# A change to a kernel

A Trainium2 kernel in Tile for eight cores. Each change is traced through the code before it is run; then its result is given, and at the end why.

## The inputs

From the reference program:

~~~python
kernel_name = 'mk_cond_seq_d2_seqx_r2_e56039'
~~~

The reference program's inputs, by name, type and shape, before any split over the cores:

~~~text
x: bfloat16 [8, 1024, 512]
cond_1024: bfloat16 [8, 512]
L0_cond_Wqkv: bfloat16 [512, 1536]
L0_cond_bqkv: bfloat16 [1536]
L0_cond_Wproj: bfloat16 [512, 512]
L0_cond_bproj: bfloat16 [512]
L0_cond_W1: bfloat16 [512, 2048]
L0_cond_b1: bfloat16 [2048]
L0_cond_W2: bfloat16 [2048, 512]
L0_cond_b2: bfloat16 [512]
L0_cond_Wt: bfloat16 [512, 3072]
L0_cond_bt: bfloat16 [3072]
L0_cond_g1: bfloat16 [512]
L0_cond_be1: bfloat16 [512]
L0_cond_g2: bfloat16 [512]
L0_cond_be2: bfloat16 [512]
L1_cond_w_proj: bfloat16 [1024, 512]
L1_cond_b_proj: bfloat16 [1024]
L1_cond_rms_weight: bfloat16 [512]
~~~

## The kernel

This version passes the check below.

~~~python
from collections import deque
import concourse.bass as bass
from concourse import mybir
from concourse.masks import make_identity
BF = mybir.dt.bfloat16
F32 = mybir.dt.float32
ALU = mybir.AluOpType
ACT = mybir.ActivationFunctionType
AX = mybir.AxisListType
CHUNKS = [(0, 256), (256, 256), (512, 128), (640, 128), (768, 128), (896, 128)]
SPLIT = 33
MAGIC = 12582912.0
EPS_Q = 1e-5
def input_shard_spec():
    return {
        "x": (("core_a", "core_b", "hbm"), None, None),
        "cond_1024": (("core_a", "core_b", "hbm"), None),
    }
def kernel(tc, ins, outs):
    nc = tc.nc
    out = outs[0]
    g = lambda n: ins["L0_cond_" + n]
    l1 = lambda n: ins["L1_cond_" + n]
    x_d = ins["x"][0]
    c_d = ins["cond_1024"]
    PE, SC, DV = mybir.EngineType.PE, mybir.EngineType.Activation, mybir.EngineType.DVE
    from contextlib import ExitStack
    es = ExitStack()
    with es:
        P = es.enter_context(tc.sbuf_pool(name="const", bufs=1))
        w2b = es.enter_context(tc.sbuf_pool(name="work2", bufs=2))
        w1b = es.enter_context(tc.sbuf_pool(name="work1", bufs=1))
        sm = es.enter_context(tc.sbuf_pool(name="small", bufs=4))
        U = es.enter_context(tc.sbuf_pool(name="union", bufs=1))
        KB = 1024
        O_WT, O_WQKV, O_HT, O_XB, O_XN, O_WPJ, O_WL = 0, 24 * KB, 36 * KB, 44 * KB, 52 * KB, 56 * KB, 60 * KB
        O_WQ = 68 * KB
        O_PT = 70 * KB
        def pt_tile():
            return U.tile([128, 2, 512], BF, name="pt", tag="pt", bufs=10, offset=O_PT)
        ps_s = es.enter_context(tc.psum_pool(name="ps_s", bufs=3))
        ps_o = es.enter_context(tc.psum_pool(name="ps_o", bufs=1))
        ps_d = es.enter_context(tc.psum_pool(name="ps_d", bufs=1))
        def stile():
            return ps_s.tile([128, 2, 512], F32, name="s", tag="s")
        rowc = P.tile([4, 128], BF, name="rowc")
        rows = P.tile([44, 128], BF, name="rows")
        rows2 = P.tile([36, 128], BF, name="rows2")
        R = {}
        def ld_rows(eng, tile_, base, name, ap, off, n):
            eng.dma_start(
                out=tile_[off : off + n, :], in_=ap.rearrange("(a p) -> a p", p=128)
            )
            R[name] = base + off
        xb = U.tile([128, 8, 512], BF, name="xb", offset=O_XB)
        x_t = x_d.rearrange("(t p) f -> p t f", p=128)
        wt = U.tile([128, 4, 3072], BF, name="wt", offset=O_WT)
        wt_t = g("Wt").rearrange("(k p) n -> p k n", p=128)
        wqkv = U.tile([128, 4, 1536], BF, name="wqkv", offset=O_WQKV)
        wqkv_t = g("Wqkv").rearrange("(k p) n -> p k n", p=128)
        nc.sync.dma_start(out=xb[:, 0:2, :], in_=x_t[:, 0:2, :])
        ld_rows(nc.scalar, rowc, 0, "c", c_d[0], 0, 4)
        nc.sync.dma_start(out=xb[:, 2:4, :], in_=x_t[:, 2:4, :])
        ld_rows(nc.scalar, rows, 4, "bqkv", g("bqkv"), 32, 12)
        ld_rows(nc.scalar, rows, 4, "bt", g("bt"), 0, 24)
        nc.sync.dma_start(out=wt[:, :, 0:1024], in_=wt_t[:, :, 0:1024])
        def ld_qk(c0):
            for o in (c0, 512 + c0):
                nc.sync.dma_start(out=wqkv[:, :, o : o + 256], in_=wqkv_t[:, :, o : o + 256])
        ld_qk(0)
        nc.sync.dma_start(out=wqkv[:, :, 1024:1536], in_=wqkv_t[:, :, 1024:1536])
        nc.sync.dma_start(out=xb[:, 4:6, :], in_=x_t[:, 4:6, :])
        nc.sync.dma_start(out=xb[:, 6:8, :], in_=x_t[:, 6:8, :])
        ld_qk(256)
        ld_rows(nc.sync, rows2, 48, "g2", g("g2"), 0, 4)
        ld_rows(nc.sync, rows2, 48, "be2", g("be2"), 4, 4)
        ld_rows(nc.sync, rows2, 48, "b1", g("b1"), 8, 16)
        ld_rows(nc.sync, rows2, 48, "bp1", l1("b_proj"), 24, 8)
        ld_rows(nc.sync, rows2, 48, "rmsw", l1("rms_weight"), 32, 4)
        nc.sync.dma_start(out=wt[:, :, 1024:2048], in_=wt_t[:, :, 1024:2048])
        nc.sync.dma_start(out=wt[:, :, 2048:3072], in_=wt_t[:, :, 2048:3072])
        wpj = U.tile([128, 4, 512], BF, name="wpj", offset=O_WPJ)
        nc.sync.dma_start(out=wpj[:], in_=g("Wproj").rearrange("(k p) n -> p k n", p=128))
        bcs = P.tile([128, 5, 512], BF, name="bcs")
        for i, ap in enumerate(
            [g("bt")[1024:1536], g("bt")[2560:3072], g("bproj"), g("b2"), c_d[0]]
        ):
            nc.sync.dma_start(out=bcs[:, i, :], in_=ap[0:512].partition_broadcast(128))
        wl = U.tile([128, 8, 512], BF, name="wl", offset=O_WL)
        nc.sync.dma_start(out=wl[:], in_=l1("w_proj").rearrange("(a p) n -> p a n", p=128))
        w1 = P.tile([128, 4, 2048], BF, name="w1")
        nc.sync.dma_start(out=w1[:], in_=g("W1").rearrange("(k p) n -> p k n", p=128))
        w2 = P.tile([128, 16, 512], BF, name="w2")
        nc.sync.dma_start(out=w2[:], in_=g("W2").rearrange("(k p) n -> p k n", p=128))
        idb = P.tile([128, 128], BF, name="idb")
        make_identity(nc, idb[:])
        ld_rows(nc.gpsimd, rows, 4, "g1", g("g1"), 24, 4)
        ld_rows(nc.gpsimd, rows, 4, "be1", g("be1"), 28, 4)
        idf = P.tile([128, 128], F32, name="idf")
        mhalf = P.tile([128, 8], F32, name="mhalf")
        nc.vector.memset(mhalf[:], -0.5)
        onesf = P.tile([128, 128], F32, name="onesf")
        nc.vector.memset(onesf[:], 1.0)
        vaug = P.tile([128, 8, 16, 33], BF, name="vaug")
        nc.vector.memset(vaug[:, :, :, 32:33], 1.0)
        with tc.manual_schedule(engines={PE, SC, DV}):
            cols = P.tile([128, 48], F32, name="cols")
            cols2 = P.tile([128, 36], F32, name="cols2")
            warm = U.tile([128, 512], BF, name="warm", offset=O_WQ)
            nc.vector.memset(warm[:], 0.0)
            wps_ = stile()
            def warmup(n):
                for _ in range(n):
                    nc.tensor.matmul(wps_[:, 0, :], warm[:, 0:128], warm[:], start=True, stop=True)
            mv0 = sm.tile([128, 4, 2], F32, name="mv0")
            def bn0(t):
                st = sm.tile([128, 6], F32, name="st", tag="st")
                nc.vector.bn_stats(st[:], xb[:, t, :])
                nc.vector.bn_aggr(mv0[:, t, :], st[:])
            ve0 = sm.tile([128, 4], F32, name="ve0")
            rs0 = sm.tile([128, 4], F32, name="rs0")
            def pow0(o):
                nc.vector.tensor_scalar(
                    ve0[:, o : o + 2], mv0[:, o : o + 2, 1], 1e-5, None, op0=ALU.add
                )
                nc.gpsimd.tensor_tensor(
                    rs0[:, o : o + 2], ve0[:, o : o + 2], mhalf[:, 0:2], op=ALU.pow
                )
            warmup(6)
            bn0(0)
            bn0(1)
            pow0(0)
            tps = stile()
            rps = tps[:, 0, :].bitcast(BF)
            nc.tensor.transpose(rps[:, 0:4], rowc[:, :], idb[0:4, 0:4])
            bn0(2)
            nc.vector.tensor_copy(cols[:, 0:4], rps[:, 0:4])
            bn0(3)
            def col(n, i=0, m=1):
                r = R[n] + i
                return cols[:, r : r + m] if r < 48 else cols2[:, r - 48 : r - 48 + m]
            th = sm.tile([128, 4], F32, name="th")
            nc.scalar.activation(th[:], col("c", 0, 4), ACT.Tanh, scale=0.5)
            sc1 = sm.tile([128, 4], F32, name="sc1")
            nc.vector.tensor_scalar(sc1[:], th[:], 0.5, 0.5, op0=ALU.mult, op1=ALU.add)
            sc = P.tile([128, 4], BF, name="sc")
            nc.vector.tensor_tensor(sc[:], sc1[:], col("c", 0, 4), op=ALU.mult)
            scb = U.tile([128, 4, 128], BF, name="scb", offset=O_WQ + KB)
            pow0(2)
            warmup(2)
            nc.tensor.transpose(rps[:, 4:48], rows[:, :], idb[0:44, 0:44])
            warmup(6)
            def tp_cols(ps, js):
                for n, j in enumerate(js):
                    for k in range(4):
                        nc.tensor.matmul(
                            ps[:, n : n + 1],
                            wt[:, k, j * 128 : (j + 1) * 128],
                            sc[:, k : k + 1],
                            start=(k == 0),
                            stop=(k == 3),
                        )
            def mod_pre(j0, nm):
                if nm in bt1s:
                    return bt1s[nm]
                bt1 = P.tile([128, 4], F32, name="bt1" + nm)
                nc.vector.tensor_scalar(bt1[:], col("bt", j0 + 4, 4), 1.0, None, op0=ALU.add)
                bt1s[nm] = bt1
                return bt1
            bt1s = {}
            def mod_coef(ps, j0, gn, bn, nm):
                bt1 = mod_pre(j0, nm)
                s1 = sm.tile([128, 4], F32, name="s1" + nm)
                nc.vector.tensor_tensor(s1[:], ps[:, 4:8], bt1[:], op=ALU.add)
                sh = sm.tile([128, 4], F32, name="sh" + nm)
                nc.vector.tensor_tensor(sh[:], ps[:, 0:4], col("bt", j0, 4), op=ALU.add)
                a = P.tile([128, 4], F32, name="a" + nm)
                nc.vector.tensor_tensor(a[:], s1[:], col(gn, 0, 4), op=ALU.mult)
                b = P.tile([128, 4], F32, name="b" + nm)
                nc.vector.tensor_tensor(b[:], s1[:], col(bn, 0, 4), op=ALU.mult)
                nc.vector.tensor_tensor(b[:], b[:], sh[:], op=ALU.add)
                return a, b
            tp1 = stile()[:, 0, :]
            tp_cols(tp1, range(0, 8))
            tail_mode = [False]
            def ln_stats(srcs, nm):
                n = len(srcs)
                mv = sm.tile([128, 4, 2], F32, name="mv" + nm, tag="mv")
                for i, s in enumerate(srcs):
                    st = sm.tile([128, 6], F32, name="st", tag="st")
                    nc.vector.bn_stats(st[:], s)
                    nc.vector.bn_aggr(mv[:, i, :], st[:])
                ve = sm.tile([128, 4], F32, name="ve" + nm, tag="ve")
                nc.vector.tensor_scalar(ve[:, 0:n], mv[:, 0:n, 1], 1e-5, None, op0=ALU.add)
                rs = sm.tile([128, 4], F32, name="rs" + nm, tag="rs")
                nc.gpsimd.tensor_tensor(rs[:, 0:n], ve[:, 0:n], mhalf[:, 0:n], op=ALU.pow)
                return mv, rs
            hT = U.tile([128, 4, 1024], BF, name="hT", offset=O_HT)
            qT = [P.tile([128, 1024], BF, name=f"qT{j}") for j in range(4)]
            kT = [P.tile([128, 1024], BF, name=f"kT{j}") for j in range(4)]
            xns = {}
            def ln1_norm(G, pr):
                if pr == 0:
                    xns[G] = U.tile([128, 4, 512], BF, name=f"xn{G}", offset=O_XN)
                xn = xns[G]
                ts = [4 * G + 2 * pr, 4 * G + 2 * pr + 1]
                if G == 0:
                    mv, rs = mv0, rs0
                else:
                    mv, rs = ln_stats([xb[:, t, :] for t in ts], f"g{G}{pr}")
                o = 2 * pr if G == 0 else 0
                for i, t in enumerate(ts):
                    nc.vector.tensor_scalar(
                        xn[:, 2 * pr + i, :], xb[:, t, :], mv[:, o + i, 0:1], rs[:, o + i : o + i + 1],
                        op0=ALU.subtract, op1=ALU.mult,
                    )
            def ln1_tr2(G):
                xn = xns[G]
                pb = stile()[:].rearrange("p a b -> p (a b)").bitcast(BF)
                for k in range(4):
                    for i in range(4):
                        nc.tensor.transpose(
                            pb[:, k * 512 + i * 128 : k * 512 + (i + 1) * 128],
                            xn[:, i, k * 128 : (k + 1) * 128], idb[:],
                        )
                def ev():
                    for k in range(4):
                        dst = hT[:, k, G * 512 : (G + 1) * 512]
                        src = pb[:, k * 512 : (k + 1) * 512]
                        if k % 2 == 0:
                            nc.vector.tensor_scalar(
                                dst, src, a1[:, k : k + 1], b1m[:, k : k + 1],
                                op0=ALU.mult, op1=ALU.add,
                            )
                        else:
                            nc.scalar.activation(
                                dst, src, ACT.Identity,
                                bias=b1m[:, k : k + 1], scale=a1[:, k : k + 1],
                            )
                return ev
            def ln1_tr(G):
                xn = xns[G]
                for kp in range(2):
                    s = stile()
                    for kk in range(2):
                        pb = s[:, kk, :].bitcast(BF)
                        for i in range(4):
                            nc.tensor.transpose(
                                pb[:, i * 128 : (i + 1) * 128],
                                xn[:, i, (kp * 2 + kk) * 128 : (kp * 2 + kk + 1) * 128], idb[:],
                            )
                    for kk in range(2):
                        k = kp * 2 + kk
                        pb = s[:, kk, :].bitcast(BF)
                        dst = hT[:, k, G * 512 : (G + 1) * 512]
                        if kk == 0:
                            nc.vector.tensor_scalar(
                                dst, pb[:, 0:512], a1[:, k : k + 1], b1m[:, k : k + 1],
                                op0=ALU.mult, op1=ALU.add,
                            )
                        else:
                            nc.scalar.activation(
                                dst, pb[:, 0:512], ACT.Identity,
                                bias=b1m[:, k : k + 1], scale=a1[:, k : k + 1],
                            )
            def dps():
                return ps_d.tile([128, 512], F32, name="d", tag="d")
            def qk_mm(ps, ft, G):
                for k in range(4):
                    nc.tensor.matmul(
                        ps, wqkv[:, k, ft * 128 : (ft + 1) * 128],
                        hT[:, k, G * 512 : (G + 1) * 512], start=(k == 0), stop=(k == 3),
                    )
            def qk_ev(dst, ps, ft, G, act=False):
                if act:
                    nc.scalar.activation(
                        dst[:, G * 512 : (G + 1) * 512], ps, ACT.Identity, bias=col("bqkv", ft)
                    )
                else:
                    nc.vector.tensor_scalar(
                        dst[:, G * 512 : (G + 1) * 512], ps, col("bqkv", ft), None, op0=ALU.add
                    )
            def qk_proj(dst, ft, G):
                ps = dps()[:]
                qk_mm(ps, ft, G)
                qk_ev(dst, ps, ft, G)
            def qk_pair(j, G, act=False):
                s = stile()
                qk_mm(s[:, 0, :], 4 + j, G)
                qk_mm(s[:, 1, :], j, G)
                qk_ev(kT[j], s[:, 0, :], 4 + j, G)
                qk_ev(qT[j], s[:, 1, :], j, G, act)
            def qk_pair_post(j, G, qact):
                s = stile()
                qk_mm(s[:, 0, :], 4 + j, G)
                qk_mm(s[:, 1, :], j, G)
                def ev():
                    qk_ev(kT[j], s[:, 0, :], 4 + j, G, True)
                    qk_ev(qT[j], s[:, 1, :], j, G, qact)
                return ev
            def v_mm(ps, t):
                for k in range(4):
                    nc.tensor.matmul(
                        ps, hT[:, k, t * 128 : (t + 1) * 128], wqkv[:, k, 1024:1536],
                        start=(k == 0), stop=(k == 3),
                    )
            def v_ev(ps, t):
                nc.vector.tensor_copy(
                    vaug[:, t, :, 0:32], ps.rearrange("p (h d) -> p h d", d=32)
                )
            def v_proj(t):
                ps = dps()[:]
                v_mm(ps, t)
                v_ev(ps, t)
            def v_pair(t):
                s = stile()
                for i in range(2):
                    v_mm(s[:, i, :], t + i)
                for i in range(2):
                    v_ev(s[:, i, :], t + i)
            ln1_norm(0, 0)
            nc.vector.tensor_copy(cols[:, 4:48], rps[:, 4:48])
            mod_pre(0, "m1")
            ln1_norm(0, 1)
            a1, b1m = mod_coef(tp1, 0, "g1", "be1", "m1")
            ln1_tr(0)
            qk_pair(0, 0, act=True)
            nc.vector.tensor_copy(idf[:], idb[:])
            nc.vector.tensor_copy(scb[:], sc[:].unsqueeze(2).to_broadcast([128, 4, 128]))
            ln1_norm(1, 0)
            ln1_norm(1, 1)
        with tc.manual_schedule(engines={PE, SC}):
            xr = P.tile([128, 8, 512], F32, name="xr")
            rw = P.tile([128, 2, 512], F32, name="rw")
            wrow, srow = (rw[:, i, :] for i in range(2))
            gb = P.tile([128, 2, 512], BF, name="gb")
            gate1, gate2 = (gb[:, i, :] for i in range(2))
            r1 = P.tile([128, 2, 512], BF, name="r1")
            wps = P.tile([128, 4, 512], BF, name="wps")
            b1c = P.tile([128, 16], F32, name="b1c")
            w2s = w2
            a2b = {}
            def f_rows2():
                ps = dps()
                pb = ps[:].bitcast(BF)
                nc.tensor.transpose(pb[:, 0:36], rows2[0:36, :], idb[0:36, 0:36])
                nc.vector.tensor_copy(cols2[:], pb[:, 0:36])
            def f_mod2():
                ps = dps()
                tp_cols(ps, range(12, 20))
                a2, b2 = mod_coef(ps, 12, "g2", "be2", "m2")
                b2b = P.tile([128, 4], BF, name="b2b")
                nc.vector.tensor_copy(b2b[:], b2[:])
                a2b["a2"], a2b["b2b"] = a2, b2b
            def f_w1bias(c, then=None):
                ps = dps()
                fs = slice(8 * c, 8 * c + 8)
                for f in range(8 * c, 8 * c + 8):
                    for k in range(4):
                        nc.tensor.matmul(
                            ps[:, f : f + 1], w1[:, k, f * 128 : (f + 1) * 128],
                            a2b["b2b"][:, k : k + 1], start=(k == 0), stop=(k == 3),
                        )
                if then is not None:
                    then(ps[:, 16:17])
                nc.vector.tensor_tensor(
                    b1c[:, fs], ps[:, fs], col("b1", 8 * c, 8), op=ALU.add
                )
                for k in range(4):
                    cs = w1[:, k, 1024 * c : 1024 * c + 1024]
                    side.appendleft((0, lambda k=k, cs=cs: nc.vector.tensor_scalar(
                        cs, cs, a2b["a2"][:, k : k + 1], None, op0=ALU.mult
                    )))
            def f_gate(dst, c0, bi):
                def f():
                    ps = dps()
                    for k in range(4):
                        nc.tensor.matmul(
                            ps[:], scb[:, k, :], wt[:, k, c0 : c0 + 512],
                            start=(k == 0), stop=(k == 3),
                        )
                    nc.vector.tensor_tensor(dst, ps[:], bcs[:, bi, :], op=ALU.add)
                return f
            bvb = P.tile([128, 4, 128], BF, name="bvb")
            def f_bv():
                nc.vector.tensor_copy(
                    bvb[:], col("bqkv", 8, 4).unsqueeze(2).to_broadcast([128, 4, 128])
                )
                ps = dps()
                for k in range(4):
                    nc.tensor.matmul(
                        ps[:], bvb[:, k, :], wpj[:, k, :], start=(k == 0), stop=(k == 3)
                    )
                rt = w2b.tile([128, 512], BF, name="rt", tag="wq2")
                nc.vector.tensor_tensor(rt[:], ps[:], bcs[:, 2, :], op=ALU.add)
                nc.vector.tensor_tensor(r1[:, 0, :], rt[:], gate1, op=ALU.mult)
                for t in range(8):
                    f_xr(t)
                for k in range(4):
                    nc.vector.tensor_tensor(wps[:, k, :], wpj[:, k, :], gate1, op=ALU.mult)
                nc.gpsimd.tensor_tensor(r1[:, 1, :], bcs[:, 3, :], gate2, op=ALU.mult)
            def f_xr(t):
                nc.gpsimd.tensor_tensor(xr[:, t, :], xb[:, t, :], r1[:, 0, :], op=ALU.add)
            def f_w2s(k0):
                nc.vector.tensor_tensor(
                    w2s[:, k0 : k0 + 2, :], w2[:, k0 : k0 + 2, :],
                    gate2.unsqueeze(1).to_broadcast([128, 2, 512]), op=ALU.mult,
                )
            def f_w2p(k):
                nc.gpsimd.tensor_tensor(w2s[:, k, :], w2[:, k, :], gate2, op=ALU.mult)
            def f_l1_a():
                cb = bcs[:, 4, :]
                am = sm.tile([128, 1], F32, name="am")
                nc.vector.tensor_reduce(
                    am[:], cb, axis=AX.X, op=ALU.max, apply_absolute_value=True
                )
                nc.vector.tensor_scalar(am[:], am[:], EPS_Q, None, op0=ALU.max)
                ivs = P.tile([128, 1], F32, name="ivs")
                nc.vector.tensor_scalar(ivs[:], am[:], 1.0 / 127.0, None, op0=ALU.mult)
                scl = P.tile([128, 1], F32, name="scl")
                nc.vector.reciprocal(scl[:], am[:])
                nc.vector.tensor_scalar(scl[:], scl[:], 127.0, None, op0=ALU.mult)
                cf = w1b.tile([128, 512], F32, name="cf", tag="cbt")
                nc.vector.tensor_scalar(cf[:], cb, scl[:], MAGIC, op0=ALU.mult, op1=ALU.add)
                nc.vector.tensor_scalar(
                    cf[:], cf[:], MAGIC + 127.0, MAGIC - 128.0, op0=ALU.min, op1=ALU.max
                )
                cq = U.tile([128, 512], BF, name="cq", offset=O_WQ)
                nc.vector.tensor_scalar(cq[:], cf[:], -MAGIC, None, op0=ALU.add)
                rsum = P.tile([128, 8], F32, name="rsum")
                a2b["cq"], a2b["rsum"], a2b["ivs"] = cq, rsum, ivs
            def f_l1_s(a):
                jk = w2b.tile([128, 512], BF, name="jk", tag="jk")
                nc.scalar.activation(
                    jk[:], wl[:, a, :], ACT.Abs, accum_out=a2b["rsum"][:, a : a + 1]
                )
            def f_l1_b(ps):
                rs1 = sm.tile([128, 1], F32, name="rs1")
                nc.vector.tensor_reduce(rs1[:], a2b["rsum"][:], axis=AX.X, op=ALU.add)
                nc.tensor.matmul(ps, onesf[:], rs1[:], start=True, stop=True)
                mean = P.tile([128, 1], F32, name="mean")
                nc.vector.tensor_scalar(
                    mean[:], ps, 1.0 / (1024 * 512), EPS_Q, op0=ALU.mult, op1=ALU.max
                )
                hi = P.tile([128, 2], F32, name="hi")
                nc.vector.tensor_scalar(hi[:, 0:1], mean[:], 0.5, None, op0=ALU.mult)
                nc.vector.tensor_scalar(hi[:, 1:2], mean[:], -0.5, None, op0=ALU.mult)
                emb = P.tile([128, 2, 8], F32, name="emb2")
                a2b["emb2"], a2b["mean"], a2b["hi"] = emb, mean, hi
            def f_l1_q(a, i):
                t3 = w2b.tile([128, 512], BF, name="wq3", tag="wq3")
                nc.vector.scalar_tensor_tensor(
                    t3[:], wl[:, a, :], a2b["hi"][:, i : i + 1], a2b["cq"][:],
                    op0=ALU.is_lt if i else ALU.is_gt, op1=ALU.mult,
                    accum_out=a2b["emb2"][:, i, a : a + 1],
                )
            def f_l1_c():
                emb = P.tile([128, 8], F32, name="emb")
                a2b["emb"] = emb
                e2 = a2b["emb2"]
                nc.vector.tensor_tensor(emb[:], e2[:, 0, :], e2[:, 1, :], op=ALU.subtract)
                nc.vector.tensor_scalar(
                    emb[:], emb[:], a2b["mean"][:], a2b["ivs"][:], op0=ALU.mult, op1=ALU.mult
                )
                nc.vector.tensor_tensor(emb[:], emb[:], col("bp1", 0, 8), op=ALU.add)
                wc = P.tile([128, 4], F32, name="wc")
                nc.vector.tensor_scalar(wc[:], emb[:, 0:4], 1.0, None, op0=ALU.add)
                nc.vector.tensor_tensor(wc[:], wc[:], col("rmsw", 0, 4), op=ALU.mult)
                a2b["wc"] = wc
            def f_l1_d(which):
                src = a2b["wc"][:, 0:4] if which == 0 else a2b["emb"][:, 4:8]
                cbt = w1b.tile([128, 4, 128], F32, name="cbt", tag="cbt")
                nc.vector.tensor_copy(cbt[:], src.unsqueeze(2).to_broadcast([128, 4, 128]))
                ps = dps()
                for k in range(4):
                    nc.tensor.matmul(
                        ps[:, k * 128 : (k + 1) * 128], cbt[:, k, :], idf[:],
                        start=True, stop=True,
                    )
                nc.vector.tensor_copy(wrow if which == 0 else srow, ps[:])
            chains = []
            def qt_pair(j):
                s = stile()
                for i in range(2):
                    qk_mm(s[:, i, :], j + i, 1)
                for i in range(2):
                    qk_ev(qT[j + i], s[:, i, :], j + i, 1)
            pre = {
                0: lambda: qk_pair_post(1, 0, True),
                1: lambda: v_pair(0),
                2: lambda: ln1_tr2(1),
                3: lambda: v_pair(4),
                4: lambda: v_pair(6),
                5: lambda: qk_pair_post(2, 0, False),
                6: lambda: qk_pair_post(3, 0, False),
            }
            def l1_fin():
                f_l1_c()
                f_l1_d(0)
            at = {
                0: lambda: v_proj(2),
                1: lambda: v_proj(3),
                2: lambda: qk_proj(kT[0], 4, 1),
                3: lambda: qk_proj(kT[1], 5, 1),
                4: f_rows2,
                5: lambda: qk_proj(kT[2], 6, 1),
                6: lambda: qk_proj(kT[3], 7, 1),
                7: f_mod2,
                8: f_gate(gate1, 1024, 0),
                9: f_gate(gate2, 2560, 1),
                10: f_bv,
                11: lambda: f_w1bias(0),
                12: lambda: qk_proj(qT[0], 0, 1),
                13: lambda: f_w1bias(1, f_l1_b),
                14: lambda: qk_proj(qT[1], 1, 1),
                15: lambda: qk_proj(qT[2], 2, 1),
                16: lambda: qk_proj(qT[3], 3, 1),
            }
            side = deque()
            actq = deque()
            side.append((4, f_l1_a))
            for a in range(8):
                actq.append((5, lambda a=a: f_l1_s(a)))
            for k0 in range(0, 8, 2):
                side.append((12, lambda k0=k0: f_w2s(k0)))
            for a in range(8):
                for i in range(2):
                    side.append((15, lambda a=a, i=i: f_l1_q(a, i)))
            side.append((15, f_l1_c))
            poolq = deque(range(8, 16))
            cond2 = deque([lambda: f_l1_d(0), lambda: f_l1_d(1)])
            def run_need(p):
                if p in pre:
                    return pre.pop(p)()
            def take_side(p):
                if side and p >= side[0][0]:
                    side.popleft()[1]()
            def slot(p):
                if p >= 11 and poolq:
                    f_w2p(poolq.popleft())
                hold = [c for c in chains if c["st"].get("held")]
                if hold:
                    hold[0]["q"].popleft()[2]()
                    hold[0]["p"] = p
                    take_side(p)
                    return
                if p in at:
                    at.pop(p)()
                    take_side(p)
                    return
                if p > 15 and not side and cond2:
                    cond2.popleft()()
                    return
                for ch in sorted(eligible(), key=lambda c: c["q"][0][0] not in ("ot", "proj", "h2")):
                    q = ch["q"]
                    if p >= mlp_from and q[0][0] != "burst" and p >= q[0][1] + ch["p"]:
                        q.popleft()[2]()
                        ch["p"] = p
                        take_side(p)
                        return
                for _ in range(3):
                    take_side(p)
            def eligible():
                r = []
                for i, ch in enumerate(chains):
                    if ch["q"] and not any(
                        c["q"] for c in chains[: i - 1 if ch["small"] else i]
                        if c["small"] == ch["small"]
                    ):
                        r.append(ch)
                return r
            def burst_chain(p):
                if any(c["st"].get("held") for c in chains):
                    return None
                for ch in eligible():
                    if ch["q"][0][0] == "burst" and p >= ch["p"] + ch["q"][0][1] and p > w2_ready:
                        return ch
                return None
            def l1_done():
                while side:
                    side.popleft()[1]()
                while cond2:
                    cond2.popleft()()
            mlp_from, w2_ready = 18, 19
            deferred = []
            def flush():
                d = list(deferred)
                deferred.clear()
                for f in d:
                    f()
            ev_tiles = {}
            tail_cc = []
            def ev_tile(tk):
                return U.tile(
                    [128, 8, 512], BF, name=f"every_{tk}",
                    offset=O_PT + (tk - 6) * 8 * KB if tk >= 6 else O_WT + (tk % 2) * 8 * KB,
                )
            def send(cc, recv, dst, src):
                inc = cc.remote_dma_broadcast_einops(
                    dst[:], src[:], remote_sem=recv, repeat="R p f -> S p R f"
                )
                cc.wait_inc(recv, inc, acquire=[dst[:]])
            def bcast(dst, src):
                if tail_cc:
                    send(tail_cc[0], tail_cc.pop(1), dst, src)
                    return
                with tc.collective(
                    replica_groups=[list(range(8))], shared_outs=[dst[:]], sems=1
                ) as cc:
                    send(cc, cc.sems[0], dst, src)
            def mlp_chunk(ci, p0, last):
                q0, Q = CHUNKS[ci]
                nq = Q // 128
                on = on_tiles[ci]
                t0 = q0 // 128
                st = {"u": 0}
                small = Q == 128
                nsm = ci % 2
                x1 = U.tile(
                    [128, nq, 512], F32, name=f"x1_{ci}",
                    offset=O_HT + ((4 + 2 * nsm) * KB if small else 0),
                )
                o_x1b = (4, 10)[nsm] if small else (ci % 2) * 6
                x1b = U.tile([128, nq, 512], F32, name=f"x1b_{ci}", offset=O_XB + o_x1b * KB)
                onT = U.tile(
                    [128, 4, Q], BF, name=f"onT_{ci}", offset=O_WPJ + ((2 + nsm) * KB if small else 0)
                )
                if small:
                    o_s = (O_WT + 22 * KB, O_WT + 20 * KB)[nsm]
                    xn2 = U.tile([128, nq, 512], BF, name=f"xn2_{ci}", offset=o_s)
                    h2T = U.tile([128, 4, Q], BF, name=f"h2T_{ci}", offset=o_s + KB)
                    o_h = (O_WQKV + 8 * KB, O_WT + 16 * KB)[nsm]
                else:
                    xn2 = w1b.tile([128, 2, 512], BF, name="xn2", tag="xn2")
                    h2T = w1b.tile([128, 4, 256], BF, name="h2T", tag="h2T")
                    o_h = O_WQKV
                h1 = U.tile([128, 16, Q], BF, name=f"h1_{ci}", offset=o_h)
                gT = h1
                def f_ot():
                    ps = dps()
                    pb = ps[:].bitcast(BF)
                    for k in range(4):
                        for qs in range(nq):
                            nc.tensor.transpose(
                                pb[:, k * Q + qs * 128 : k * Q + (qs + 1) * 128],
                                on[:, qs, k * 128 : (k + 1) * 128], idb[:],
                            )
                    nc.vector.tensor_copy(
                        onT[:, :, 0:Q], pb[:, 0 : 4 * Q].rearrange("p (k q) -> p k q", k=4)
                    )
                def f_proj(qs):
                    ps = dps()
                    for k in range(4):
                        nc.tensor.matmul(
                            ps[:], onT[:, k, qs * 128 : (qs + 1) * 128], wps[:, k, :],
                            start=(k == 0), stop=(k == 3),
                        )
                    nc.vector.tensor_tensor(x1[:, qs, :], ps[:], xr[:, t0 + qs, :], op=ALU.add)
                    mv, rs = ln_stats([x1[:, qs, :]], f"c{ci}{qs}")
                    deferred.append(
                        lambda: nc.vector.tensor_scalar(
                            xn2[:, qs, :], x1[:, qs, :], mv[:, 0, 0:1], rs[:, 0:1],
                            op0=ALU.subtract, op1=ALU.mult,
                        )
                    )
                def f_h2():
                    for i in range(nq):
                        (nc.vector if tail_mode[0] else nc.gpsimd).tensor_tensor(x1b[:, i, :], x1[:, i, :], r1[:, 1, :], op=ALU.add)
                    ps = dps()
                    pb = ps[:].bitcast(BF)
                    for k in range(4):
                        for i in range(nq):
                            nc.tensor.transpose(
                                pb[:, k * Q + i * 128 : k * Q + (i + 1) * 128],
                                xn2[:, i, k * 128 : (k + 1) * 128], idb[:],
                            )
                    nc.vector.tensor_copy(
                        h2T[:, :, 0:Q], pb[:, 0 : 4 * Q].rearrange("p (k q) -> p k q", k=4)
                    )
                fpu = 512 // Q
                def w1_mm(ps, u):
                    for i in range(fpu):
                        f = u * fpu + i
                        for k in range(4):
                            nc.tensor.matmul(
                                ps[:, i * Q : (i + 1) * Q], w1[:, k, f * 128 : (f + 1) * 128],
                                h2T[:, k, 0:Q], start=(k == 0), stop=(k == 3),
                            )
                def w1_ev(ps, u):
                    nc.vector.tensor_tensor(
                        h1[:, u * fpu : (u + 1) * fpu, 0:Q],
                        ps.rearrange("p (f q) -> p f q", q=Q),
                        b1c[:, u * fpu : (u + 1) * fpu].unsqueeze(2).to_broadcast([128, fpu, Q]),
                        op=ALU.add,
                    )
                def f_w1(u):
                    st["u"] = u + 1
                    ps = dps()[:]
                    w1_mm(ps, u)
                    w1_ev(ps, u)
                def w1_pair(u):
                    s = stile()
                    for i in range(2):
                        w1_mm(s[:, i, :], u + i)
                    for i in range(2):
                        w1_ev(s[:, i, :], u + i)
                nu = 16 // fpu
                half = nu - 2 if nu == 8 else nu // 2
                hf = half * fpu
                def f_gelu(hh):
                    fs = slice(hf, 16) if hh else slice(0, hf)
                    nc.scalar.activation(gT[:, fs, 0:Q], h1[:, fs, 0:Q], ACT.Gelu)
                def f_burst(qk_next):
                    f_gelu(0)
                    for u in range(half, nu, 2):
                        w1_pair(u)
                    f_gelu(1)
                    r = qk_next()
                    f_w2h(0, 0)
                    f_w2h(0, 1)
                    return r
                def f_w2h(qs, part):
                    st["held"] = part == 0
                    if part == 0:
                        st["d"] = dps()[:]
                    for k in range(part * 8, part * 8 + 8):
                        nc.tensor.matmul(
                            st["d"], gT[:, k, qs * 128 : (qs + 1) * 128], w2s[:, k, :],
                            start=(k == 0), stop=(k == 15),
                        )
                    if part == 1:
                        st["n"] = qs + 1
                        f_fin([qs], st["d"])
                def t_gelu(u, n):
                    nc.scalar.activation(
                        gT[:, u * fpu : (u + n) * fpu, 0:Q], h1[:, u * fpu : (u + n) * fpu, 0:Q], ACT.Gelu
                    )
                def t_w1(u):
                    w1_pair(u)
                    t_gelu(u, 1)
                    t_gelu(u + 1, 1)
                def t_w1s(u):
                    f_w1(u)
                    t_gelu(u, 1)
                def t_w2(part):
                    if part == 0:
                        st["s"] = stile()
                    f_w2(part)
                def tail_items(q):
                    r = []
                    for it in q:
                        if it[0] == "ot":
                            r.append((it[2], 0.5, 0.9))
                        elif it[0] == "proj":
                            r.append((it[2], 1.1, 2.9))
                        elif it[0] == "h2":
                            r.append((it[2], 0.5, 0.9))
                        elif it[0] == "burst":
                            u = st["u"]
                            if u:
                                r.append((lambda u=u: t_gelu(0, u), 0.0, 0.0))
                            if u % 2:
                                r.append((lambda u=u: t_w1s(u), 1.1, 0.0))
                                u += 1
                            for v in range(u, nu, 2):
                                r.append((lambda v=v: t_w1(v), 2.2, 2.6 if v + 2 >= nu else 0.0))
                            for part in range(4):
                                r.append((lambda part=part: t_w2(part), 1.1 * nq, 0.0))
                            break
                        elif it[0] == "w2":
                            r.append((it[2], 2.1, 0.0))
                    return r
                def f_w2(part):
                    for qs in range(nq):
                        f_w2q(qs, part)
                    if part == 3:
                        f_fin(range(nq))
                def f_w2q(qs, part):
                    ps = st["s"][:, qs, :]
                    for k in range(part * 4, part * 4 + 4):
                        nc.tensor.matmul(
                            ps, gT[:, k, qs * 128 : (qs + 1) * 128], w2s[:, k, :],
                            start=(k == 0), stop=(k == 15),
                        )
                def f_fin(qr, dsrc=None):
                    if not last:
                        l1_done()
                    ms = sm.tile([128, 2], F32, name="ms", tag="ms")
                    x2s = []
                    for n, qs in enumerate(qr):
                        tk = t0 + qs
                        x2 = U.tile([128, 512], F32, name=f"x2_{tk}", offset=O_WL + (tk % 2) * 2 * KB)
                        x2s.append(x2)
                        nc.vector.tensor_tensor(x2[:], st["s"][:, qs, :] if dsrc is None else dsrc, x1b[:, qs, :], op=ALU.add)
                    for n, qs in enumerate(qr):
                        jk = w2b.tile([128, 512], BF, name="jk", tag="jk")
                        nc.vector.scalar_tensor_tensor(
                            jk[:], x2s[n][:], 1.0 / 512.0, x2s[n][:], op0=ALU.mult, op1=ALU.mult,
                            accum_out=ms[:, n : n + 1],
                        )
                    nc.vector.tensor_scalar(ms[:, 0:len(qr)], ms[:, 0:len(qr)], 1e-6, None, op0=ALU.add)
                    inv = sm.tile([128, 2], F32, name="inv", tag="inv")
                    nc.gpsimd.tensor_tensor(inv[:, 0:len(qr)], ms[:, 0:len(qr)], mhalf[:, 0:len(qr)], op=ALU.pow)
                    deferred.append(lambda: f_fin2(qr, x2s, inv))
                def f_fin2(qr, x2s, inv):
                    ys = []
                    for n, qs in enumerate(qr):
                        tk = t0 + qs
                        y = U.tile([128, 512], F32, name=f"y_{tk}", offset=O_WL + 4 * KB + (tk % 2) * 2 * KB)
                        ys.append(y)
                        nc.vector.scalar_tensor_tensor(
                            y[:], x2s[n][:], inv[:, n : n + 1], wrow, op0=ALU.mult, op1=ALU.mult
                        )
                    for n, qs in enumerate(qr):
                        tk = t0 + qs
                        yo = U.tile([128, 512], BF, name=f"yo_{tk}", offset=O_WQ + (tk % 2) * KB)
                        (nc.vector if tail_mode[0] else nc.gpsimd).tensor_tensor(
                            yo[:], ys[n][:], srow, op=ALU.add
                        )
                        every = ev_tiles.pop(tk) if tk in ev_tiles else ev_tile(tk)
                        bcast(every, yo)
                        nc.sync.dma_start(
                            out=out[:, tk * 128 : tk * 128 + 128, :].rearrange("r p f -> p r f"), in_=every[:]
                        )
                q = deque()
                q.append(("ot", p0 + 1, f_ot))
                for qs in range(nq):
                    q.append(("proj", 1, lambda qs=qs: f_proj(qs)))
                q.append(("h2", 3 if ci == 0 else 2, f_h2))
                for u in range(half):
                    q.append(("w1", 1, lambda u=u: f_w1(u)))
                q.append(("burst", 1, f_burst))
                for qs in range(1, nq):
                    for part in range(2):
                        q.append(("w2", 1, lambda qs=qs, part=part: f_w2h(qs, part)))
                chains.append({"q": q, "st": st, "t0": t0, "nq": nq, "ci": ci, "small": small, "p": 0, "tail": tail_items})
            periods = []
            for ci, (q0, Q) in enumerate(CHUNKS):
                kpb = max(1, 512 // Q)
                for j in range(4):
                    for kb in range(8 // kpb):
                        periods.append((ci, j, kb, kpb))
            av_order = list(periods)
            periods[2:8] = [periods[i] for i in (4, 5, 2, 3, 6, 7)]
            on_tiles = {}
            o_ps = {}
            SCALE = 32.0**-0.5
            def emit_qk(p):
                ci, j, kb, kpb = periods[p]
                q0, Q = CHUNKS[ci]
                res = [stile(), stile()]
                for i in range(kpb):
                    kt = kb * kpb + i
                    for h in range(4):
                        nc.tensor.matmul(
                            res[h // 2][:, h % 2, i * Q : (i + 1) * Q],
                            kT[j][32 * h : 32 * h + 32, kt * 128 : (kt + 1) * 128],
                            qT[j][32 * h : 32 * h + 32, q0 : q0 + Q],
                            start=True, stop=True,
                        )
                return res
            def emit_exp(p, ss):
                ci, j, kb, kpb = periods[p]
                q0, Q = CHUNKS[ci]
                W = Q * kpb
                res = []
                for s in ss:
                    pt = pt_tile()
                    nc.scalar.activation(pt[:, :, 0:W], s[:, :, 0:W], ACT.Exp, scale=SCALE)
                    res.append(pt)
                return res
            def emit_av(p, key, pts):
                ci, j, kb, kpb = key
                q0, Q = CHUNKS[ci]
                nq = Q // 128
                if kb == 0:
                    o_ps["t"] = ps_o.tile([128, 2, 4, 33], F32, name="o", tag="o")
                o = o_ps["t"]
                for i in range(kpb):
                    kt = kb * kpb + i
                    for qs in range(nq):
                        for h in range(4):
                            nc.tensor.matmul(
                                o[:, qs, h, :],
                                pts[h // 2][:, h % 2, i * Q + qs * 128 : i * Q + (qs + 1) * 128],
                                vaug[:, kt, 4 * j + h, :],
                                start=(kt == 0 and qs == 0 and h == 0), stop=(kt == 7),
                                skip_group_check=True,
                            )
                if kb == 8 // kpb - 1:
                    if j == 0:
                        on_tiles[ci] = P.tile([128, CHUNKS[ci][1] // 128, 512], BF, name=f"on_{ci}")
                    on = on_tiles[ci]
                    rec = sm.tile([128, 2, 4], F32, name="rec", tag="rec")
                    nc.vector.reciprocal(rec[:, 0:nq, :], o[:, 0:nq, :, 32])
                    nc.vector.tensor_tensor(
                        on[:, 0:nq, j * 128 : (j + 1) * 128].rearrange("p q (h d) -> p q h d", d=32),
                        o[:, 0:nq, :, 0:32],
                        rec[:, 0:nq, :].unsqueeze(3).to_broadcast([128, nq, 4, 32]),
                        op=ALU.mult,
                    )
                    if j == 3:
                        mlp_chunk(ci, p + 1, ci == len(CHUNKS) - 1)
            NP = len(periods)
            ss = emit_qk(0)
            done = {}
            nav = 0
            def avs(p, upto, limit):
                nonlocal nav
                n = 0
                while nav < NP and n < limit and av_order[nav] in done and done[av_order[nav]][0] <= upto:
                    emit_av(p, av_order[nav], done.pop(av_order[nav])[1])
                    nav += 1
                    n += 1
            def run_periods(lo, hi):
                nonlocal ss
                for p in range(lo, hi):
                    bc = burst_chain(p)
                    if bc is not None:
                        pts = emit_exp(p, ss)
                        done[periods[p]] = (p, pts)
                        avs(p, p - 1, 2)
                        flush()
                        bc["p"] = p
                        ss = bc["q"].popleft()[2](lambda: emit_qk(p + 1) if p + 1 < NP else None)
                        continue
                    post = run_need(p)
                    nss = emit_qk(p + 1) if p + 1 < NP else None
                    pts = emit_exp(p, ss)
                    done[periods[p]] = (p, pts)
                    if post is not None:
                        post()
                    if actq and p >= actq[0][0]:
                        actq.popleft()[1]()
                    avs(p, p - 1, 1)
                    old = list(deferred)
                    deferred.clear()
                    slot(p)
                    avs(p, p - 1, 1)
                    for f in old:
                        f()
                    ss = nss
            run_periods(0, SPLIT)
        with tc.manual_schedule(engines={PE, SC, DV}):
            run_periods(SPLIT, NP)
            avs(NP, NP, NP)
            now = 0.0
            l1_done()
            flush()
            tail_mode[0] = True
            tails = [[0.0, deque(ch["tail"](ch["q"]))] for ch in chains if ch["q"]]
            left = [ch for ch in chains if ch["q"]]
            tks = [ch["t0"] + n for ch in left for n in range(ch["st"].get("n", 0), ch["nq"])]
            for tk in tks:
                ev_tiles[tk] = ev_tile(tk)
            outs_t = [ev_tiles[tk] for tk in tks]
        with (
            tc.manual_schedule(engines={PE, SC, DV, mybir.EngineType.Pool}),
            tc.collective(
                replica_groups=[list(range(8))], shared_outs=[e[:] for e in outs_t], sems=len(outs_t)
            ) as cc,
        ):
            if True:
                tail_cc.append(cc)
                tail_cc.extend(cc.sems)
                prev_t = None
                while any(t[1] for t in tails):
                    live = [t for t in tails if t[1]]
                    rdy = [t for t in live if t[0] <= now]
                    lead = [t for t in rdy if t[1][0][2] > 0.5]
                    t = lead[0] if lead else rdy[0] if rdy else min(live, key=lambda t: t[0])
                    now = max(now, t[0])
                    fn, cost, lat = t[1].popleft()
                    if t is prev_t:
                        flush()
                    d = list(deferred)
                    deferred.clear()
                    fn()
                    for f in d:
                        f()
                    prev_t = t
                    now += cost
                    t[0] = now + lat
                flush()
~~~

## The check

Each version is built for the chip and then run in the instruction-level simulator with its race detector on. The run must end, and the outputs must be finite and agree with the reference within bounds. A version can fail by a data race, a semaphore race, a deadlock, NaN or inf, wrong values, a read of memory that it has not written, or a refusal by the build. The simulator fills memory that was never written with NaN and refuses most reads of bytes that still belong to an earlier tile. Tile gives a tile its slot at its first write; tiles of one tag take their slots in the order in which the code first writes them, while other ready work may be reordered; a deadlock over slots is found when the kernel is built.

## Change 1, to the kernel above

~~~diff
--- before.py
+++ after.py
@@ -550,6 +550,7 @@
                     return
                 if p > 15 and not side and cond2:
                     cond2.popleft()()
+                    release()
                     return
                 for ch in sorted(eligible(), key=lambda c: c["q"][0][0] not in ("ot", "proj", "h2")):
                     q = ch["q"]
@@ -576,11 +577,17 @@
                     if ch["q"][0][0] == "burst" and p >= ch["p"] + ch["q"][0][1] and p > w2_ready:
                         return ch
                 return None
+            held_fin = []
+            def release():
+                if not cond2 and not side:
+                    deferred.extend(held_fin)
+                    held_fin.clear()
             def l1_done():
                 while side:
                     side.popleft()[1]()
                 while cond2:
                     cond2.popleft()()
+                release()
             mlp_from, w2_ready = 18, 19
             deferred = []
             def flush():
@@ -783,7 +790,7 @@
                             start=(k == 0), stop=(k == 15),
                         )
                 def f_fin(qr, dsrc=None):
-                    if not last:
+                    if t0 + qr[0] > 1 and not last:
                         l1_done()
                     ms = sm.tile([128, 2], F32, name="ms", tag="ms")
                     x2s = []
@@ -801,7 +808,7 @@
                     nc.vector.tensor_scalar(ms[:, 0:len(qr)], ms[:, 0:len(qr)], 1e-6, None, op0=ALU.add)
                     inv = sm.tile([128, 2], F32, name="inv", tag="inv")
                     nc.gpsimd.tensor_tensor(inv[:, 0:len(qr)], ms[:, 0:len(qr)], mhalf[:, 0:len(qr)], op=ALU.pow)
-                    deferred.append(lambda: f_fin2(qr, x2s, inv))
+                    (held_fin if side or cond2 else deferred).append(lambda: f_fin2(qr, x2s, inv))
                 def f_fin2(qr, x2s, inv):
                     ys = []
                     for n, qs in enumerate(qr):
@@ -811,6 +818,17 @@
                         nc.vector.scalar_tensor_tensor(
                             y[:], x2s[n][:], inv[:, n : n + 1], wrow, op0=ALU.mult, op1=ALU.mult
                         )
+                    if tail_mode[0] and t0 + qr[-1] == 7:
+                        for h in range(2):
+                            hs = slice(256 * h, 256 * h + 256)
+                            yo = U.tile([128, 256], BF, name=f"yo_7_{h}", offset=O_WQ + KB + h * 512)
+                            nc.vector.tensor_tensor(yo[:], ys[-1][:, hs], srow[:, hs], op=ALU.add)
+                            every = ev_tiles.pop((7, h))
+                            bcast(every, yo)
+                            nc.sync.dma_start(
+                                out=out[:, 896:1024, hs].rearrange("r p f -> p r f"), in_=every[:]
+                            )
+                        return
                     for n, qs in enumerate(qr):
                         tk = t0 + qs
                         yo = U.tile([128, 512], BF, name=f"yo_{tk}", offset=O_WQ + (tk % 2) * KB)
@@ -951,9 +969,13 @@
             tails = [[0.0, deque(ch["tail"](ch["q"]))] for ch in chains if ch["q"]]
             left = [ch for ch in chains if ch["q"]]
             tks = [ch["t0"] + n for ch in left for n in range(ch["st"].get("n", 0), ch["nq"])]
-            for tk in tks:
+            for tk in tks[:-1]:
                 ev_tiles[tk] = ev_tile(tk)
-            outs_t = [ev_tiles[tk] for tk in tks]
+            for h in range(2):
+                ev_tiles[(7, h)] = U.tile(
+                    [128, 8, 256], BF, name=f"every_7_{h}", offset=O_PT + (8 + 4 * h) * KB
+                )
+            outs_t = [ev_tiles[tk] for tk in tks[:-1]] + [ev_tiles[(7, h)] for h in range(2)]
         with (
             tc.manual_schedule(engines={PE, SC, DV, mybir.EngineType.Pool}),
             tc.collective(
@@ -965,7 +987,7 @@
                 tail_cc.extend(cc.sems)
                 prev_t = None
                 while any(t[1] for t in tails):
-                    live = [t for t in tails if t[1]]
+                    live = [t for t in tails if t[1]][:2]
                     rdy = [t for t in live if t[0] <= now]
                     lead = [t for t in rdy if t[1][0][2] > 0.5]
                     t = lead[0] if lead else rdy[0] if rdy else min(live, key=lambda t: t[0])
~~~

### Trace

1. The hunks, in order.
 - `slot` calls `release()` after a `cond2` item.
 - `held_fin` and `release()` are new, and `l1_done` ends in `release()`.
 - `f_fin` skips `l1_done()` when `t0 + qr[0]` is 0 or 1.
 - `f_fin2` goes to `held_fin` while `side` or `cond2` has items.
 - `f_fin2` splits token tile 7 in the tail into two 256-column halves: `yo_7_0/1`, two broadcasts, two output DMAs.
 - The tail makes `every_7_0/1` in place of `every_7`, and one more semaphore.
 - `live` keeps two chains at most.

2. Names. `release` and `held_fin` are bound before `run_periods` is called, and `deferred` is bound before any call of `release`. The closures resolve.

3. Tail halves. Each `yo_7_h` is 256 x 2 = 512 bytes at `O_WQ + KB + h*512`, so both fill the 1 KiB that `yo_7` had. Each `every_7_h` is 8 x 256 x 2 = 4 KiB, at `O_PT` + 8 and + 12 KiB, the same 8 KiB as `every_7`. The `pt` ring of ten 2 KiB tiles ends its reads at `avs(NP, NP, NP)`, before these writes. The add is all SBUF on the vector engine. `out[:, 896:1024, hs]` and the tile are both p, 8, 256. This closes.

4. Tail semaphores. `sems=len(outs_t)` rises by one and `tail_cc.pop(1)` is called once per broadcast, twice for tile 7. Every unfinished tile takes one, so none runs out. The last chunk is tile 7 and has `nq` = 1, hence `ys[-1]` is its y and `tks[-1]` is 7. This closes.

5. `[:2]` on `live` only lessens interleaving. Small chunks share offsets by `ci % 2`, and two adjacent chains have different parity. Closed.

6. The removed drain. Question: what does `l1_done()` protect in `f_fin` for tiles 0 and 1? `x2` sits at `O_WL + (tk % 2) * 2 * KB`, and `wl` is `[128, 8, 512]` BF at `O_WL`, 8 KiB. `x2_0` covers `wl` rows a = 0, 1; `x2_1` covers a = 2, 3. `f_l1_q` reads `wl[:, a, :]`. So it matters whether `side` still holds `f_l1_q` when `x2_0` is written.

7. Counting `side`. It starts with `f_l1_a`, four `f_w2s`, sixteen `f_l1_q`, one `f_l1_c`. Period 4 takes `f_l1_a`. At 11, `f_w1bias(0)` prepends four and one is taken: 3 prepended left; 12: 2; 13: four more, one taken: 5; 14: 4; 15: 3; 16: 2. At 17 no `at` item and no chain item is due, so three are taken: the last two and one `f_w2s`. Left: 3 + 16 + 1 = 20.

8. Chunk 0. Its 16 periods end at 15; the reordered block has caught up by period 8, so the last AV is at 16 and `p0` is 17. `ot` runs at 18 (19 left), `proj` at 19 and 20 (18, 17), three items each at 21 and 22 (14, 11), `h2` at 23 (10), six `w1` at 24 to 29 (4 left). The burst is at 30, takes no side item, and `f_burst` itself calls `f_w2h(0, 0)` and `f_w2h(0, 1)`, hence `f_fin([0])`. `side` then holds `f_l1_q(6,1)`, `f_l1_q(7,0)`, `f_l1_q(7,1)`, `f_l1_c`. The old code drained these before `x2_0`.

9. After it. Period 31: `f_w2h(1, 0)`, then `f_l1_q(6,1)`. Period 32: `f_w2h(1, 1)` with `f_fin([1])`, then `f_l1_q(7,0)`. Period 33, in the second block with the vector engine scheduled by hand: three takes, `f_l1_q(7,1)` and `f_l1_c`. Periods 34 and 35 run `cond2`, and `release` then hands on both held finals. `y` and `yo` are thus after the reads of `wl` and `cq`; the hold does what it should for them.

10. Are `x2` bytes corrupted? The late reads are a = 6, 7, at 6 to 8 KiB of `wl`; `x2_0` and `x2_1` use 0 to 4 KiB. No byte is lost, so wrong values do not follow.

11. Slot question: may `x2_0` take bytes of `wl` while `wl` has later readers? A tile is released as a whole, after all its accessors, and `f_l1_q(7,1)`, written in period 33, is one. So the first write of `x2_0` at period 30 depends on an instruction written three periods later.

12. Who waits on `x2_0`? It reads `st["d"]`, a tile of `ps_d` with `bufs=1`. `f_w2h(1, 0)` at 31 takes `dps()` again, so its matmuls wait for `x2_0`. PE is scheduled by hand, so all later PE work stands behind them: QK of 32 onward. `f_l1_q(7,1)` needs only `hi`, `cq`, `wl` and a `wq3` buffer, but it lies in the next `manual_schedule` block, with DV in its fixed order. If that block comes after the first one, the ring closes: `x2_0` waits for `wl`, `wl` for period 33, period 33 for the first block, and that for `x2_0`. If the vector instruction may move ahead of that boundary, the ring is open; the printed lines do not show which.

13. Other places. `x2s` and `inv` of the held finals: `inv` has four buffers and two finals held, so no ring there. `x2_2` is written well after period 35.

14. Weighing. The tail halves, semaphores and `[:2]` close. The one open fault is `x2_0` over a `wl` that still has readers, one of them past the block boundary, with PE held through the single `ps_d` slot. The forecast is a slot deadlock found at the build, with doubt over whether release is judged by whole tile and across blocks.

Verdict before the run: it deadlocks (chance of passing: 42 in 100).

### Result

The version passed the check.

## Why change 1 passed

A near version deadlocked:

~~~text
concourse.bass_interp.DeadlockException: Deadlock detected!
Tile x1b_5_3713 (needed by I-3860, InstTensorTensor from kernel.py::675) is waiting for a slot of tag 'offset=55296 bytes=2048 bufs=1 align_bytes=32' of pool 'union' (bufs=1); all of that tag's slots are held by x1b_3_2788.
If the tiles on a line above must be live at the same time, raise bufs= for their tag or give some of them another tag.
If tiles on the same bytes must be live at the same time, give one of them other bytes, for example with offset= or a larger ring window.
[cut]
~~~

From that version to this one:

~~~diff
--- before.py
+++ after.py
@@ -988,5 +988,5 @@
                 prev_t = None
                 while any(t[1] for t in tails):
-                    live = [t for t in tails if t[1]]
+                    live = [t for t in tails if t[1]][:2]
                     rdy = [t for t in live if t[0] <= now]
                     lead = [t for t in rdy if t[1][0][2] > 0.5]
~~~

The riskiest place is the tail. By hand count (not run), the two `cond2` items, formerly drained inside `f_fin`, now use the slots of periods 34 and 35, so chunk 1's `ot` moves from 34 to 36. The delay carries through, and at period 63 chunk 3 has not reached its burst: chunks 3, 4 and 5 all enter `tails`.

Chunks 3 and 5 both have `nsm` = 1, so `x1b` lies at `O_XB` + 10 KiB = 54 KiB = 55296 for both. That is the offset in the near version's message, where `x1b_5` waits on `x1b_3`. There `live` held every unfinished chain, so chunk 5's `f_h2` could be issued before chunk 3's `f_fin`, the last reader of `x1b_3`. In `tail_mode` both are vector work under a manual schedule that includes `DV`, so the write waits for a release that lies behind it.

`[:2]` admits chunk 5 only when chunk 3's or chunk 4's queue is empty; by the costs in `tail_items` chunk 3's is empty first here, hence chunk 5 comes after its `f_fin`. Any two chains then live are, in this kernel, neighbours of opposite parity. The deciding rule comes from the message: one slot on those bytes, held until the earlier tile is done.

The base kernel had unlimited `live`; by the same count its drain at period 30 lets chunk 3's burst, and so its `f_fin`, run at period 61, and only chunks 4 and 5 reach its tail.

On a chip. No chip run of this version is shown, and a pass in the simulator leaves that open.

The trace in hindsight. Step 12 went wrong. It turned an unsettled point, whether "that block comes after the first one", into the forecast. The count of four `side` items left at period 30 is right, and so are the readers named. The step also puts "QK of 32" behind the matmuls of `f_w2h(1, 0)`. Period 31 calls `emit_qk(p + 1)` before `slot(p)`, so the first QK behind them is that of period 33.

But `f_l1_q(7,1)` is the first vector instruction of the second block: in period 33 the AV is for `kb` = 0, which emits no reciprocal, and the finals are in `held_fin`. Nothing before it in that block's vector order needs `x2_0`, so the ring needs the block boundary itself to stop it, which no printed line states. The pass shows the ring is open; whether by early issue or by a finer release of `wl` is not shown.

Step 5 closed `[:2]` as merely lessening interleaving. It had the parity fact, yet never counted the chains left or asked what happens with three. The shared `o_x1b` and the two periods lost to `cond2` were printed. Step 4 rests on the same missing count: against the base, `sems=len(outs_t)` rises by two, from 2 to 4, because tile 5 joins the tail as well. Its conclusion stands, since every broadcast still has a semaphore of its own.

To carry over. When a change moves queued work into later slots, recount which chains reach the tail, and check that chains sharing fixed offsets by parity cannot be live together under a manually ordered engine.
